# Sharing the per-tile edge add between VectorE and GpSimd in the edge pipeline

A Trainium2 kernel in raw Bass, reviewed for correctness before it was run.

## The reference

~~~python
import numpy as np
import jax
import jax.numpy as jnp
def _softmax(x, axis=-1):
    return jax.nn.softmax(x, axis=axis)
def _gelu(x):
    return jax.nn.gelu(x, approximate=True)
def _silu(x):
    return jax.nn.silu(x)
def _sigmoid(x):
    return jax.nn.sigmoid(x)
def _layernorm(x, axis=-1, eps=1e-05):
    m = jnp.mean(x, axis=axis, keepdims=True)
    v = jnp.var(x, axis=axis, keepdims=True)
    return (x - m) / jnp.sqrt(v + eps)
def _scatter_add(tgt, idx, src, axis=0):
    return tgt.at[idx].add(src)
def _segment_sum(src, seg, n):
    return jax.ops.segment_sum(src, seg, n)
kernel_name = 'mk_gnn_preln_d1_gnn_r32_5e6e5a'
def setup_inputs(seed: int=0):
    np.random.seed(seed)
    _w = jnp.asarray
    def _rec_inputs():
        import jax
        import jax.numpy as jnp
        _gk = jax.random.key(seed)
        x = -0.0003713 + 1 * jax.random.normal(jax.random.fold_in(_gk, 1), (50000, 256), jnp.float32)
        src = jax.random.randint(jax.random.fold_in(_gk, 2), (25000,), 0, 50000, jnp.int32)
        dst = jnp.minimum((50000 * jax.random.uniform(jax.random.fold_in(_gk, 3), (25000,)) ** 2.0).astype(jnp.int32), 49999)
        _o = jnp.argsort(dst, stable=True)
        src = src[_o]
        dst = dst[_o]
        edge_attr_256 = -6.47781e-05 + 0.999943 * jax.random.normal(jax.random.fold_in(_gk, 12), (25000, 256), jnp.float32)
        return (x, src, dst, edge_attr_256)
    x, src, dst, edge_attr_256 = _rec_inputs()
    def _L0_gnn_setup():
        import jax, jax.numpy as jnp
        import numpy as np
        N_NODES = 50000
        N_EDGES = 25000
        DIM2 = 256
        N_TYPES = 256
        N_HEADS = 4
        TEMP = 1.0
        key = jax.random.key(seed)
        ks = jax.random.split(key, 8)
        src_embedding = jax.random.normal(ks[0], (N_NODES, DIM2), jnp.float32)
        edge_embedding = jax.random.normal(ks[1], (N_EDGES, DIM2), jnp.float32)
        src_idx = jax.random.randint(ks[2], (N_EDGES,), 0, N_NODES)
        dst_idx = jax.random.randint(ks[3], (N_EDGES,), 0, N_NODES)
        W_fc = jax.random.normal(ks[4], (N_TYPES, DIM2), jnp.float32) / np.sqrt(DIM2)
        b_fc = jnp.zeros((N_TYPES,), jnp.float32)
        Q = jax.random.normal(ks[5], (N_HEADS, N_TYPES), jnp.float32) / np.sqrt(N_TYPES)
        Wg = jax.random.normal(ks[6], (N_HEADS, N_TYPES), jnp.float32) / np.sqrt(N_TYPES)
        bg = jnp.zeros((N_HEADS,), jnp.float32)
        return {'src_embedding': src_embedding, 'edge_embedding': edge_embedding, 'W_fc': W_fc, 'b_fc': b_fc, 'Q': Q, 'Wg': Wg, 'bg': bg, 'src_idx': src_idx, 'dst_idx': dst_idx}
    _L0_gnn_all = _L0_gnn_setup()
    _L0_gnn_in = {k: v for k, v in _L0_gnn_all.items() if k in ('W_fc', 'b_fc', 'Q', 'Wg', 'bg')}
    del _L0_gnn_all
    return {'x': x, 'src': src, 'dst': dst, 'edge_attr_256': edge_attr_256, 'L0_gnn_W_fc': _L0_gnn_in['W_fc'], 'L0_gnn_b_fc': _L0_gnn_in['b_fc'], 'L0_gnn_Q': _L0_gnn_in['Q'], 'L0_gnn_Wg': _L0_gnn_in['Wg'], 'L0_gnn_bg': _L0_gnn_in['bg']}
def reference(x, src, dst, edge_attr_256, L0_gnn_W_fc, L0_gnn_b_fc, L0_gnn_Q, L0_gnn_Wg, L0_gnn_bg):
    import jax
    import jax.numpy as jnp
    def _L0_gnn_ref(src_embedding, edge_embedding, W_fc, b_fc, Q, Wg, bg, src_idx, dst_idx):
        import jax, jax.numpy as jnp
        import numpy as np
        N_NODES = 50000
        N_EDGES = 25000
        DIM2 = 256
        N_TYPES = 256
        N_HEADS = 4
        TEMP = 1.0
        msg = jax.nn.relu(src_embedding[src_idx] + edge_embedding)
        p = msg @ W_fc.T + b_fc
        scores = p @ Q.T / TEMP
        smax = jax.ops.segment_max(scores, dst_idx, num_segments=N_NODES)
        smax = jnp.where(jnp.isfinite(smax), smax, 0.0)
        w = jnp.exp(scores - smax[dst_idx])
        denom = jax.ops.segment_sum(w, dst_idx, num_segments=N_NODES)
        alpha = w / jnp.maximum(denom[dst_idx], 1e-09)
        pooled = jnp.stack([jax.ops.segment_sum(alpha[:, h:h + 1] * p, dst_idx, num_segments=N_NODES) for h in range(N_HEADS)], axis=1)
        deg = jax.ops.segment_sum(jnp.ones((p.shape[0],), p.dtype), dst_idx, num_segments=N_NODES)
        mean_p = jax.ops.segment_sum(p, dst_idx, num_segments=N_NODES) / jnp.maximum(deg, 1.0)[:, None]
        gate = jax.nn.softmax(mean_p @ Wg.T + bg, axis=-1)
        predict = jax.nn.sigmoid(jnp.einsum('nh,nht->nt', gate, pooled))
        return predict
    h = jnp.maximum(_layernorm(x, axis=-1), 0.0)
    x = x + _L0_gnn_ref(h, edge_attr_256, L0_gnn_W_fc, L0_gnn_b_fc, L0_gnn_Q, L0_gnn_Wg, L0_gnn_bg, src, dst)
    return x
_drawn_inputs = setup_inputs
def setup_inputs(seed=0):
    import zlib
    import numpy as np
    out = dict(_drawn_inputs(seed))
    spreads = {'L0_gnn_b_fc': (0.0, 0.737), 'L0_gnn_bg': (0.0, 0.8)}
    factors = {'L0_gnn_Q': 6.237, 'L0_gnn_Wg': 8.0}
    for name, (base, spread) in spreads.items():
        noise = np.random.default_rng([zlib.crc32(name.encode()), seed]).standard_normal(out[name].shape)
        drawn = base * np.exp(spread * noise) if base else spread * noise
        out[name] = jnp.asarray(drawn.astype(out[name].dtype))
    for name, factor in factors.items():
        out[name] = (out[name] * factor).astype(out[name].dtype)
    return out
~~~

## The kernel before

This version passed the check below.

Parts that the change does not touch are left out, as marked.

~~~python
from contextlib import ExitStack
import concourse.bass as bass
from concourse import mybir
F32 = mybir.dt.float32
I32 = mybir.dt.int32
ALU = mybir.AluOpType
ACT = mybir.ActivationFunctionType
AX = mybir.AxisListType
P = 128
BIG = 1.0e30
LN_EPS = 1e-5
BODY = 16
ADD_LAG, TURN_LAG, RELU_LAG, MUL_LAG, OUT_LAG = 1, 2, 3, 4, 6
def gnn_layer(nc, x, src, dst, edge_attr, w_fc, b_fc, q_w, g_w, b_g, out):
    N, D = x.shape
    E = src.shape[0]
    T = w_fc.shape[0]
    H = q_w.shape[0]
    K = 2 * H
    C = 2 * H + 1
    KD, KT = D // P, T // P
    TILES = -(-E // P)
    LAST = E - (TILES - 1) * P
    BLK = -(-TILES // P)
    TP = BLK * P
    NODES = -(-N // P)
    NP1 = NODES + 1
    PAD = 1 << 16
    SHIFT = P.bit_length() - 1
    NT = T + K
    RING = 124
    QUADS = -(-TILES // 4)
    STAGE = 8
    SPILL = TILES - RING - STAGE
    BEHIND = 12
    AHEAD_OF_PE = 36
    FIRST = 8
    TAIL = 16
    PARTS, PART = 4, 147
    COLS = PARTS * PART
    COUNT_ROW = 96
    TURNS_IN = (0, 1, 6)
    assert RING % 4 == 0 and SPILL % STAGE == 0 and SPILL <= RING and TILES % 4 == 0
    LN_GROUPS = ([(t, 1) for t in (0, 1)] + [(t, 2) for t in (2, 4, 6)] + [(t, 4) for t in range(8, TILES - 8, 4)]
                 + [(t, 2) for t in range(TILES - 8, TILES - 2, 2)] + [(t, 1) for t in (TILES - 2, TILES - 1)])
    LN_GROUP_OF = [g for g, (t0, n) in enumerate(LN_GROUPS) for _ in range(n)]
    MEASURED_IN = ([-3, -2, -1, -1, 0, 1, 2, 3, 4, 4, 5, 5] + [t - 6 for t in range(12, TILES - 8)]
                   + [TILES - 12, TILES - 11] + [t - 4 for t in range(TILES - 6, TILES - 2)]
                   + [t - 3 for t in (TILES - 2, TILES - 1)])
    COLLECTED_IN = [MEASURED_IN[t0 + n - 1] for t0, n in LN_GROUPS]
    assert len(LN_GROUP_OF) == len(MEASURED_IN) == TILES and MEASURED_IN == sorted(MEASURED_IN)
    assert all(c + 2 < t0 + 1 for c, (t0, n) in zip(COLLECTED_IN, LN_GROUPS))
    GROUP = 4
    GROUPS = -(-NODES // GROUP)
    STEPS = TILES + NODES - 1
    AHEAD = 12
    HALF = AHEAD // 2
    TURNS = STEPS // AHEAD
    NEEDS = STEPS // HALF
    WORDS = 2 * HALF
    HALVES = -(-STEPS // HALF)
    THREES = -(-(N // (GROUP * P)) // 3)
    POS = 12
    SLOTS = POS // 4
    assert STEPS % HALF and HALF % 3 == 0 and STEPS + AHEAD < 1024 and GROUPS < 128 and POS <= 16
    assert all((j * 683) >> 13 == j // POS for j in range(NODES))
    assert COLS == HALVES * HALF and TILES - P <= COUNT_ROW and THREES * 3 <= P
    FULL = N // (GROUP * P)
    assert GROUPS == FULL + 1 and FULL % 2 == 1
    LAST_WHOLE = (N - FULL * GROUP * P) // P
    XS, YS = 4, 4
    PERIOD = 12
    ROUNDS = FULL // PERIOD
    BY_POOL = (0,)
    assert FULL % 4 == 1 and (FULL - 1) % 4 in BY_POOL
    assert PERIOD % SLOTS == 0 and PERIOD % XS == 0 and LAST_WHOLE == 2 and N % P and FULL % PERIOD == 1
    scratch = nc.dram_tensor("p_spill", [SPILL // 4 * P, 4 * T], F32).ap()
    words_out = nc.dram_tensor("words", [P, 16], I32).ap()
    with ExitStack() as ctx:
        def sb(name, shape, dt=F32):
            return ctx.enter_context(nc.sbuf_tensor(name, shape, dt))
        def sem(name):
            return ctx.enter_context(nc.semaphore(name))
        bank = ctx.enter_context(nc.psum_tensor("bank", [P, 8, 512], F32))
# ... lines 85 to 97 left out
        zero = sb("zero", [P, 1])
        stats = sb("stats", [P, BODY, 6])
        mv = sb("mv", [P, BODY, 2])
        rstd = sb("rstd", [P, BODY])
        negmr = sb("negmr", [P, BODY])
        eps = sb("eps", [P, 1])
        bg_b = sb("bg_b", [P, H])
# ... lines 105 to 117 left out
        o = 0
        xg = arena[:, o:o + BODY * D].rearrange("p (t d) -> p t d", d=D); o += BODY * D
        ea = arena[:, o:o + BODY * D].rearrange("p (t d) -> p t d", d=D); o += BODY * D
        u = arena[:, o:o + 4 * D].rearrange("p (t d) -> p t d", d=D); o += 4 * D
        msg_t = arena[:, o:o + 4 * D].rearrange("p (t c e) -> p t c e", c=KD, e=P); o += 4 * D
        assert o <= 10240
        RW = BLK * P
# ... lines 125 to 128 left out
        def small(base, o, *dims):
# ... lines 130 to 134 left out
            if len(dims) > 1:
                flat_ = flat_.rearrange("p (" + " ".join(names) + ") -> p " + " ".join(names),
                                        **{k: d for k, d in zip(names[1:], dims[1:])})
            return flat_, o + n
        far_m, o = small(arena, o, BLK, 2, H)
        m_all, o = small(arena, o, BLK, 2, H)
# ... lines 141 to 204 left out
        need_n = tab[0:HALVES, o:o + 1]; o += 1
        done_k = tab[0:THREES, o:o + 3]; o += 3
        low_k, high_k = tab[0:THREES, o:o + 1], tab[0:THREES, o + 1:o + 2]; o += 2
        step_of = tab[:, o:o + BLK]; o += BLK
        assert o <= 48
        o = 16
        words = tab_i[:, 0:16]
        step_nj = tab_i[0:HALVES, o:o + HALF]; o += HALF
        floor_nj = tab_i[0:HALVES, o:o + HALF]; o += HALF
        end_k = tab_i[0:THREES, o:o + 3]; o += 3
        need_i = tab_i[0:HALVES, o:o + 1]; o += 1
        low_i, high_i = tab_i[0:THREES, o:o + 1], tab_i[0:THREES, o + 1:o + 2]; o += 2
        assert o <= 48
        pads_set = sem("pads_set")
        tile_0_in = sem("tile_0_in")
        first_in, src_in, dst_in, later_in = sem("first_in"), sem("src_in"), sem("dst_in"), sem("later_in")
        w_in, b_in = sem("w_in"), sem("b_in")
        const_set = sem("const_set")
        src_f32, src_turned, idx_ready = sem("src_f32"), sem("src_turned"), sem("idx_ready")
        w_turned, qg_turned, q_t_ready = sem("w_turned"), sem("qg_turned"), sem("q_t_ready")
        wq_done, w_ready = sem("wq_done"), sem("w_ready")
        table_step, table_summed, rows_copied = sem("table_step"), sem("table_summed"), sem("rows_copied")
        words_stored, words_in = sem("words_stored"), sem("words_in")
        dve_step, pool_step = sem("dve_step"), sem("pool_step")
        node_step = sem("node_step")
        sums_ready, mean_ready, selected = sem("sums_ready"), sem("mean_ready"), sem("selected")
        gain_ready, by_first_done = sem("gain_ready"), sem("by_first_done")
        gathered = [sem(f"gathered{k}") for k in range(BODY)]
        ea_in = [sem(f"ea_in{k}") for k in range(4)]
        stats_done, mv_done = sem("stats_done"), sem("mv_done")
        std_done, rstd_done, norm_ready = sem("std_done"), sem("rstd_done"), sem("norm_ready")
        ln_done, added, turned, relu_done = sem("ln_done"), sem("added"), sem("turned"), sem("relu_done")
        multiplied, p_out, padded = sem("multiplied"), sem("p_out"), sem("padded")
        spilled = [sem("spilled0"), sem("spilled1")]
        next_in = sem("next_in")
        rows_turned, rows_read = sem("rows_turned"), sem("rows_read")
        keep_turned, keep_set = sem("keep_turned"), sem("keep_set")
        ends_ready, ends_turned = sem("ends_ready"), sem("ends_turned")
        chain_ready, chain_turned = sem("chain_ready"), sem("chain_turned")
        diff_ready, exp_done = sem("diff_ready"), sem("exp_done")
        c_ready, wgt_summed, wgt_ready = sem("c_ready"), sem("wgt_summed"), sem("wgt_ready")
        spread_ready, stepped = sem("spread_ready"), sem("stepped")
        p_ready, zeroed = sem("p_ready"), sem("zeroed")
        reloaded = [sem("reloaded0"), sem("reloaded1")]
        sig_done, summed, last_summed = sem("sig_done"), sem("summed"), sem("last_summed")
        x_in = [sem(f"x_in{k}") for k in range(XS)]
        x_pool = [sem(f"x_pool{k}") for k in range(XS)]
        stored = [sem(f"stored{k}") for k in range(YS)]
        def rows_of(t):
            return LAST if t == TILES - 1 else P
        def x_row(t):
            return p_keep[0:rows_of(t), t, :] if t < RING else xg[0:rows_of(t), t % BODY, :]
        bound_by_shape = "the slot is below RING + STAGE and the place below POS by how the table is made"
        block = ctx.enter_context(nc.Block())
        @block.sync
        def _(sp):
            for half in range(2):
                sp.sem_inc(spilled[half], 16)
            ea_rows = edge_attr[0:(TILES - 1) * P, :].rearrange("(t p) d -> p t d", p=P)
            def load_ea(quad):
                if quad >= 4:
                    sp.wait_ge(added, 4 * quad - BODY + 4)
                to = ea[:, 4 * (quad % 4):4 * (quad % 4) + 4, :]
                if quad < QUADS - 1:
                    sp.dma_start(to, ea_rows[:, 4 * quad:4 * quad + 4, :]).then_inc(ea_in[quad % 4], 16)
                else:
                    sp.dma_start(to[:, 0:3, :], ea_rows[:, 4 * quad:4 * quad + 3, :]).then_inc(ea_in[quad % 4], 16)
                    sp.dma_start(to[0:LAST, 3, :], edge_attr[(TILES - 1) * P:E, :]).then_inc(ea_in[quad % 4], 16)
            def spill(n4):
                half = (n4 // 4) % 2
                sp.wait_ge(p_out, (RING + n4 + 4) // 2)
                sp.dma_start(scratch[n4 // 4 * P:(n4 // 4 + 1) * P, :],
                             p_keep[:, RING + 4 * half:RING + 4 * half + 4, :].rearrange("p t d -> p (t d)")
                             ).then_inc(spilled[half], 16)
            whole = (TILES - 1) * P
            def load_tiles(tile, dram, e0, done_):
                n = (whole - e0) // P - P
                sp.dma_start(tile[:, 0, :], dram[e0:e0 + P * P].rearrange("(t e) -> t e", e=P)).then_inc(done_, 16)
                sp.dma_start(tile[0:n, 1, :], dram[e0 + P * P:whole].rearrange("(t e) -> t e", e=P)).then_inc(done_, 16)
                sp.dma_start(tile[n:n + 1, 1, 0:LAST], dram[whole:E].rearrange("(t e) -> t e", t=1)).then_inc(done_, 16)
            with nc.allow_non_contiguous_dma(reason="the indices of the first tiles, turned, once"):
                sp.dma_start(idx[:, 0:1], src[0:P].rearrange("(t e) -> e t", e=P)).then_inc(tile_0_in, 16)
                sp.dma_start(idx[:, 1:FIRST], src[P:FIRST * P].rearrange("(t e) -> e t", e=P)).then_inc(first_in, 16)
            sp.wait_ge(pads_set, 1)
            load_tiles(src_i, src, 0, src_in)
            load_ea(0)
            load_ea(1)
            sp.wait_ge(pads_set, 2)
            load_tiles(dst_i, dst, 0, dst_in)
            load_ea(2)
            sp.wait_ge(pads_set, 3)
# ... lines 296 to 298 left out
            with nc.allow_non_contiguous_dma(reason="one node for each tile, twice, once"):
# ... lines 300 to 304 left out
                sp.dma_start(next_i[TILES - 2 - P:TILES - 1 - P, 1, 1:2],
                             dst[whole:whole + 1].rearrange("(t e) -> t e", e=1)).then_inc(next_in, 16)
            for quad in range(4, QUADS):
                if quad == 18:
                    sp.wait_ge(table_step, 40)
                    sp.dma_start(words_out, words).then_inc(words_stored, 16)
                if quad == 21:
                    sp.wait_ge(words_stored, 16)
                    with nc.allow_non_contiguous_dma(reason="words of a table, once"):
# ... lines 314 to 319 left out
                        sp.dma_start(free_of[:, 0:SPILL], words_out[0:SPILL, 14:15].rearrange("t o -> o t")
                                     ).then_inc(words_in, 16)
                load_ea(quad)
                n4 = 4 * quad - RING - BEHIND
                if 0 <= n4 < SPILL:
                    spill(n4)
# ... lines 326 to 331 left out
            sp.sem_inc(p_ready, RING)
            def reload(quad, half):
                steps = sp.value_load(free_of[:, bass.ds(4 * quad + 3, 1)], min_val=AHEAD + 1, max_val=STEPS + AHEAD)
                sp.wait_ge(stepped, steps)
                sp.dma_start(p_keep[:, bass.ds(4 * quad, 4), :].rearrange("p t d -> p (t d)"),
                             scratch[bass.ds(quad * P, P), :]).then_inc(reloaded[half], 16)
            reload(0, 0)
            reload(1, 1)
# ... lines 340 to 351 left out
        def _(pool):
            pool.memset(ident[:, :], 0.0).then_inc(pool_step, 1)
            pool.wait_ge(pool_step, 1)
            pool.affine_select(out=ident[:, :], in_=ident[:, :], compare_op=ALU.not_equal, fill=1.0, base=0,
                               pattern=[[-1, P]], channel_multiplier=1).then_inc(const_set, 1)
            pool.memset(ones[:, :], 1.0).then_inc(const_set, 1)
            pool.iota(tile_i[:, :], pattern=[[P, BLK]], base=0, channel_multiplier=1).then_inc(const_set, 1)
            pool.memset(eps[:, :], LN_EPS).then_inc(const_set, 1)
            pool.memset(zero[:, :], 0.0).then_inc(const_set, 1)
            pool.iota(step_nj, pattern=[[1, HALF]], base=0, channel_multiplier=HALF).then_inc(const_set, 1)
            pool.iota(end_k, pattern=[[GROUP, 3]], base=GROUP + AHEAD, channel_multiplier=3 * GROUP).then_inc(const_set, 1)
            pool.iota(column[:, :], pattern=[[1, P]], base=0, channel_multiplier=0).then_inc(const_set, 1)
            pool.iota(count_i, pattern=[[1, COLS]], base=0, channel_multiplier=0).then_inc(const_set, 1)
            pool.memset(logits[:, TILES - 1:TP, :], 0.0).then_inc(const_set, 1)
            pool.wait_ge(tile_0_in, 16)
            for t in range(TILES):
                k = t % BODY
                if t == 1:
                    pool.wait_ge(first_in, 16)
                if t == FIRST:
                    pool.wait_ge(idx_ready, 1)
                if t == RING - TAIL:
                    pool.wait_ge(table_summed, PARTS + 3)
                if t >= BODY:
                    pool.wait_ge(gathered[k], 16 * (t // BODY))
                if t >= AHEAD_OF_PE:
                    pool.wait_ge(multiplied, t - AHEAD_OF_PE + 1)
                if t >= RING + BODY:
                    pool.wait_ge(ln_done, t - BODY + 1)
                pool.indirect_dma_start(out=x_row(t), out_offset=None, in_=x,
                                        in_offset=bass.IndirectOffsetOnAxis(ap=idx[0:rows_of(t), t:t + 1], axis=0),
                                        ).then_inc(gathered[k], 16)
            sums = tot[:, 0:H, :]
            pool.wait_ge(ends_ready, 2)
            pool.tensor_scalar(sums, sums, 1e-9, None, ALU.max).then_inc(sums_ready, 1)
            pool.wait_ge(mean_ready, 1)
            pool.wait_ge(sums_ready, 1)
            pool.tensor_tensor(tot[:, 4:6, :], pair(sums)[:, :, 0, :], pair(sums)[:, :, 1, :], ALU.mult).then_inc(sums_ready, 1)
            pool.wait_ge(sums_ready, 2)
            pool.tensor_tensor(tot[:, 6, :], tot[:, 4, :], tot[:, 5, :], ALU.mult).then_inc(sums_ready, 1)
            pool.wait_ge(rows_copied, PARTS + 2)
            pool.wait_ge(chain_turned, 2)
            for b in range(BLK):
                pool.tensor_scalar(sel_1[:, b, :], step_tile[:, :], tile_f[:, b:b + 1], None, ALU.is_equal
                                   ).then_inc(selected, 1)
            pool.wait_ge(gain_ready, 1)
            by_head = lambda a: a.rearrange("p h (b e) -> p h b e", b=BLK)
            gain_of = gain[:, :, 0, :].rearrange("p b h -> p h b").unsqueeze(3).broadcast_to([P, H, BLK, P])
            pool.tensor_tensor(by_head(sums), by_head(w_run), gain_of, ALU.mult).then_inc(by_first_done, 1)
            pool.wait_ge(by_first_done, 1)
            pool.tensor_tensor(tot[:, 0:2, :], tot[:, 0:2, :], tot[:, 2:4, :], ALU.add).then_inc(by_first_done, 1)
            pool.wait_ge(by_first_done, 2)
            pool.tensor_tensor(tot[:, 0, :], tot[:, 0, :], tot[:, 1, :], ALU.add).then_inc(by_first_done, 1)
            x_later = x[0:FULL * GROUP * P, :].rearrange("(t p) d -> p t d", p=P)
            def add_four(g0, first, more):
                for slot in range(4):
                    pool.wait_ge(sig_done, g0 + slot + 1)
                    if first or slot not in BY_POOL:
                        pool.wait_ge(x_in[slot], g0 * 4 + 16)
                    else:
                        pool.wait_ge(x_pool[slot], g0 * 4)
                    pool.tensor_tensor(yout[:, slot, :, :], yout[:, slot, :, :], xin[:, slot, :, :],
# ... lines 414 to 423 left out
        def _(act):
            def normalize(t):
                m, n = t % BODY, rows_of(t)
                act.wait_ge(norm_ready, LN_GROUP_OF[t] + 1)
                if t >= 4:
                    act.wait_ge(turned, t - 4 + 1)
                nc.scalar.activation(u[0:n, t % 4, :], x_row(t), ACT.Relu, bias=negmr[0:n, m:m + 1],
                                     scale=rstd[0:n, m:m + 1]).then_inc(ln_done, 1)
            def relu(t):
                n = rows_of(t)
# ... lines 434 to 439 left out
            def root(g):
                (t, n), m = LN_GROUPS[g], LN_GROUPS[g][0] % BODY
                act.wait_ge(mv_done, t + n)
                nc.scalar.activation(rstd[:, m:m + n], mv[:, m:m + n, 1], ACT.Sqrt, bias=eps[:, 0:1]).then_inc(std_done, 1)
# ... lines 444 to 475 left out
            def load_x(g, slot):
                act.dma_start(xin[:, slot, :, :], x_rows[:, bass.ds(g * GROUP, GROUP), :]).then_inc(x_in[slot], 16)
            act.wait_ge(ln_done, TILES)
            for g in range(XS):
                load_x(g, g)
# ... lines 481 to 509 left out
            def places(z, n):
                return bank[:, 2 * z:2 * z + 2, :].rearrange("p b (h t) -> p (b h) t", h=2)[:, 0:n, :]
            def sigmoid(g, k, steps):
                act.wait_ge(stepped, steps)
                nc.scalar.activation(yout[:, k % YS, :, :], places(k % SLOTS, GROUP), ACT.Sigmoid).then_inc(sig_done, 1)
            def steps_of(three):
                word = act.value_load(done_of[:, bass.ds(three, 1)], min_val=0, max_val=(1 << 30) - 1)
                return word & 1023, (word >> 10) & 1023, word >> 20
            def store(g, slot):
                act.wait_ge(summed, g + 1)
# ... lines 520 to 524 left out
            for k in range(PERIOD):
# ... lines 526 to 532 left out
                if k:
                    store(k - 1, (k - 1) % YS)
                if k + 3 >= XS and (k + 3) % XS not in BY_POOL:
                    load_x(k + 3, (k + 3) % XS)
            with act.Fori(1, ROUNDS - 1) as r:
                for k in range(PERIOD):
# ... lines 539 to 545 left out
                    store(g - 1, (k - 1) % YS)
                    if (k + 3) % XS not in BY_POOL:
                        load_x(g + 3, (k + 3) % XS)
            for g in range((ROUNDS - 1) * PERIOD, FULL):
# ... lines 550 to 556 left out
                store(g - 1, (g - 1) % YS)
                if g + 3 < FULL and (g + 3) % XS not in BY_POOL:
                    load_x(g + 3, (g + 3) % XS)
                elif g + 3 == FULL:
# ... lines 561 to 573 left out
            for k in range(YS):
                act.wait_ge(stored[k], 16 * len(range(k, GROUPS, YS)) + (16 if k == slot else 0))
        @block.tensor
        def _(pe):
            pe.wait_ge(const_set, 10)
            pe.wait_ge(src_f32, 1)
            for b in range(BLK):
                last = nc.tensor.transpose(bank[:, 6, b * P:(b + 1) * P], src_f[:, b, :], ident[:, :])
            last.then_inc(src_turned, 1)
            pe.wait_ge(w_in, 48)
            for c in range(KD):
                for t in range(KT):
# ... lines 586 to 591 left out
            last.then_inc(qg_turned, 1)
            pe.wait_ge(q_t_ready, 1)
            pe.wait_ge(b_in, 48)
            for c in range(KD + 1):
                for t in range(KT):
                    lhs = b_col[:, t:t + 1].broadcast_to([P, P]) if c == KD else w_nat[:, t, c * P:(c + 1) * P]
                    last = nc.tensor.matmul(bank[:, 4, c * K:(c + 1) * K], lhs, q_t[:, t, :],
                                            start=(t == 0), stop=(t == KT - 1))
            last.then_inc(wq_done, 1)
            rows_in_block = (P, COUNT_ROW)
            def sum_small():
                pe.wait_ge(table_step, 13)
                for j in range(HALF):
                    for b in range(BLK):
                        n = rows_in_block[b]
                        nc.tensor.matmul(bank[0:HALVES, 7, j:j + 1], after[0:n, b, j:COLS:HALF], ones[0:n, 0:1],
                                         start=(b == 0), stop=(b == BLK - 1))
                for i in range(3):
                    for b in range(BLK):
                        nc.tensor.matmul(bank[0:THREES, 7, HALF + i:HALF + i + 1], ended[:, b, i:3 * THREES:3],
                                         ones[:, 0:1], start=(b == 0), stop=(b == BLK - 1))
                nc.tensor.matmul(bank[:, 7, HALF + 3:HALF + 4], dst_f[:, 0, :], ident[:, 0:1],
                                 start=True, stop=True).then_inc(table_summed, 1)
            def sum_rel(part):
                if part:
                    pe.wait_ge(rows_copied, part)
                else:
                    pe.wait_ge(table_step, 16)
                for b in range(BLK):
                    n = (P, COUNT_ROW + 1)[b]
                    last = nc.tensor.matmul(bank[:, 7, 0:PART], change[0:n, b, :],
                                            after[0:n, b, part * PART:(part + 1) * PART],
                                            start=(b == 0), stop=(b == BLK - 1))
                last.then_inc(table_summed, 1)
            def sum_tiles(half):
                pe.wait_ge(rows_copied, PARTS + half)
                for b in range(BLK):
                    n = rows_in_block[b]
                    last = nc.tensor.matmul(bank[:, 7, 0:2 * PART], ones[0:n, :],
                                            after[0:n, b, half * 2 * PART:(half + 1) * 2 * PART],
                                            start=(b == 0), stop=(b == BLK - 1))
                last.then_inc(table_summed, 1)
            def turn(t):
                n = rows_of(t)
                pe.wait_ge(added, t + 1)
                if t >= len(TURNS_IN):
                    pe.wait_ge(relu_done, t - len(TURNS_IN) + 1)
                for c in range(KD):
                    last = nc.tensor.transpose(bank[:, TURNS_IN[t % len(TURNS_IN)], c * P:c * P + n],
                                               u[0:n, t % 4, c * P:(c + 1) * P], ident[0:n, 0:n])
                last.then_inc(turned, 1)
            def multiply(t):
                n = rows_of(t)
                pe.wait_ge(relu_done, t + 1)
                if t >= 4:
                    pe.wait_ge(p_out, (t - 4) // 2 + 1)
                for c in range(KD):
                    last = nc.tensor.matmul(bank[0:n, 2 + t % 4, 0:NT], msg_t[:, t % 4, c, 0:n], w_all[:, c, :],
                                            start=(c == 0), stop=(c == KD - 1))
                last.then_inc(multiplied, 1)
            pe.wait_ge(idx_ready, 1)
            for k in range(TILES + MUL_LAG):
                if 0 <= k - TURN_LAG < TILES:
                    turn(k - TURN_LAG)
                if k == MUL_LAG:
                    pe.wait_ge(w_ready, 1)
                if 0 <= k - MUL_LAG:
                    multiply(k - MUL_LAG)
                if k == 20:
                    sum_small()
                elif k == 32:
                    sum_rel(0)
                elif k == 36:
                    sum_rel(1)
# ... lines 666 to 671 left out
                elif k == 52:
                    sum_tiles(1)
            pe.wait_ge(p_out, TILES // 2)
            for k in range(K):
                for b in range(BLK):
# ... lines 677 to 680 left out
            def turn_ends(cols, m, b0):
                for side in range(2):
                    for b in range(BLK):
                        last = nc.tensor.transpose(bank[0:m, b0, side * TP + b * P:side * TP + (b + 1) * P],
                                                   cols(b, side), ident[:, :])
                return last
            def turn_chain(m, count):
                pe.wait_ge(chain_ready, count)
                for b in range(BLK):
                    for side in range(2):
# ... lines 691 to 694 left out
            edge_of = lambda b, side: b * P + (P - 1) * side
            pe.wait_ge(node_step, 8)
            turn_ends(lambda b, side: keep_cols[:, b, side, :], C, 5).then_inc(keep_turned, 1)
            pe.wait_ge(ends_ready, 1)
            turn_ends(lambda b, side: top[:, :, edge_of(b, side)], H, 6).then_inc(ends_turned, 1)
            turn_chain(H, 1)
            pe.wait_ge(ends_ready, 2)
            turn_ends(lambda b, side: own[:, b, side, :], C, 6).then_inc(ends_turned, 1)
            turn_chain(C, 2)
            pe.wait_ge(selected, BLK)
            pe.wait_ge(c_ready, 1)
            c_of = lambda b: run[:, 8, b * P:(b + 1) * P]
            for n, o, cols in ((7, 2 * P, slice(0, P)), (6, 0, slice(P, STEPS))):
# ... lines 708 to 713 left out
            def steps(half, s0, k0, n, apart=3):
# ... lines 715 to 717 left out
                for k in range(n):
                    if k % apart == 0:
                        pe.wait_ge(spread_ready, s0 + k0 + min(k + apart, n))
                    p_at = nc.s_assert_within(words[k], 0, (RING + STAGE - 1) * T,
                                              skip_runtime_bounds_check_because=bound_by_shape)
                    place = nc.s_assert_within(words[HALF + k], 0, (POS - 1) * T,
                                               skip_runtime_bounds_check_because=bound_by_shape)
                    nc.tensor.matmul(places[:, bass.ds(place, T)], spread[:, k0 + k, :], p_rows[:, bass.ds(p_at, T)],
                                     start=False, stop=True, skip_group_check=True).then_inc(stepped, 1)
            pe.wait_ge(words_in, 64)
            pe.sem_inc(stepped, AHEAD)
            steps(0, 0, 0, HALF, 1)
            steps(1, 0, HALF, HALF)
            with pe.Fori(1, TURNS) as turn:
                for h in range(2):
                    steps(2 * turn + h, turn * AHEAD, h * HALF, HALF)
# ... lines 734 to 737 left out
        def _(dve):
# ... lines 739 to 936 left out
            def measure(t):
                m, n = t % BODY, rows_of(t)
                dve.wait_ge(gathered[m], 16 * (t // BODY) + 16)
                v.bn_stats(stats[0:n, m, :], x_row(t)).then_inc(stats_done, 1)
            def add_edge(t):
                n, q = rows_of(t), (t // 4) % 4
                dve.wait_ge(ln_done, t + 1)
                dve.wait_ge(ea_in[q], 16 * (t // BODY) + 16 + (16 if t // 4 == QUADS - 1 else 0))
                v.tensor_tensor(u[0:n, t % 4, :], u[0:n, t % 4, :], ea[0:n, t % BODY, :], ALU.add).then_inc(added, 1)
            def evict_two(t):
                b = 2 + t % 4
                if t < RING:
                    slot = t
                else:
                    slot = RING + (t - RING) % STAGE
                    if t >= RING + STAGE:
                        dve.wait_ge(spilled[(slot - RING) // 4], 16 * ((t - RING) // STAGE) + 16)
                if t + 2 < TILES:
                    dve.wait_ge(multiplied, t + 2)
                    v.tensor_tensor(logits[:, t:t + 2, :], bank[:, b:b + 2, T:NT],
                                    bias[:, T:NT].unsqueeze(1).broadcast_to([P, 2, K]), ALU.add)
                    v.tensor_tensor(p_keep[:, slot:slot + 2, :], bank[:, b:b + 2, 0:T],
                                    bias[:, 0:T].unsqueeze(1).broadcast_to([P, 2, T]), ALU.add).then_inc(p_out, 1)
                else:
                    v.memset(p_keep[:, slot + 1, :], 0.0).then_inc(padded, 1)
                    dve.wait_ge(multiplied, t + 2)
                    v.tensor_tensor(logits[:, t, :], bank[:, b, T:NT], bias[:, T:NT], ALU.add)
                    v.tensor_tensor(logits[0:LAST, t + 1, :], bank[0:LAST, b + 1, T:NT], bias[0:LAST, T:NT], ALU.add)
                    v.tensor_tensor(p_keep[:, slot, :], bank[:, b, 0:T], bias[:, 0:T], ALU.add)
                    dve.wait_ge(padded, 1)
                    v.tensor_tensor(p_keep[0:LAST, slot + 1, :], bank[0:LAST, b + 1, 0:T], bias[0:LAST, 0:T], ALU.add
                                    ).then_inc(p_out, 1)
            def collect(g):
                t, n = LN_GROUPS[g]
                dve.wait_ge(stats_done, t + n)
                for a in range(t, t + n):
                    rows, m = rows_of(a), a % BODY
                    v.bn_aggr(mv[0:rows, m, :], stats[0:rows, m, :]).then_inc(mv_done, 1)
            def invert(g):
                (t, n), m = LN_GROUPS[g], LN_GROUPS[g][0] % BODY
                dve.wait_ge(std_done, g + 1)
                v.reciprocal(rstd[:, m:m + n], rstd[:, m:m + n]).then_inc(rstd_done, 1)
                dve.wait_ge(rstd_done, g + 1)
                v.scalar_tensor_tensor(negmr[:, m:m + n], mv[:, m:m + n, 0], -1.0, rstd[:, m:m + n],
                                       ALU.mult, ALU.mult).then_inc(norm_ready, 1)
            for k in range(MEASURED_IN[0], TILES + OUT_LAG):
                if 0 <= k - ADD_LAG < TILES:
                    add_edge(k - ADD_LAG)
                if k % 2 and 0 <= k - OUT_LAG - 1 < TILES:
                    evict_two(k - OUT_LAG - 1)
                for g in range(len(LN_GROUPS)):
                    if COLLECTED_IN[g] == k - 2:
                        invert(g)
                for t in range(TILES):
                    if MEASURED_IN[t] == k:
                        measure(t)
                for g in range(len(LN_GROUPS)):
                    if COLLECTED_IN[g] == k:
                        collect(g)
                if k == 0:
                    finish_weights()
                table_work(k)
                node_work(k)
            dve.wait_ge(turned, TILES)
            dve.wait_ge(multiplied, TILES)
            row = lambda k: bank[:, k // 2, (k % 2) * RW:(k % 2 + 1) * RW]
            at_ends = lambda a, k: a.rearrange("p k (b e) -> p b e k", b=BLK)[:, :, 0:P:P - 1, 0:k]
            swap = lambda a: a[:, :, ::-1, :]
            dve.wait_ge(node_step, 23)
            for n in range(H):
                if n % 2 == 0:
                    dve.wait_ge(rows_turned, n // 2 + 1)
                ins = v.tensor_tensor_scan(w_run[:, n, :], neg_same, row(n), 0.0, ALU.add, ALU.max)
            then(ins)
            dve.wait_ge(rows_turned, 3)
            for n in range(H):
# ... lines 1013 to 1045 left out
            for n in range(K):
                ins = v.tensor_tensor_scan(tot[:, n, ::-1], same_next[:, ::-1], run[:, n, ::-1], 0.0,
                                           ALU.mult, ALU.max if n < H else ALU.add)
            then(ins)
            dve.wait_ge(exp_done, 2)
# ... lines 1051 to 1096 left out
            for h in range(H):
                for b in range(BLK):
                    w_of, g_of, by_last = w_of_tile(b, h), gain[:, b, 1, h:h + 1], run[:, 5, b * P:(b + 1) * P]
                    if h == 0:
                        ins = v.tensor_scalar(by_last, w_of, g_of, None, ALU.mult)
                    else:
                        ins = v.scalar_tensor_tensor(by_last, w_of, g_of, by_last, ALU.mult, ALU.add)
                then(ins)
# ... lines 1105 to 1114 left out
            def need_word(n):
                return dve.value_load(needs_of[:, bass.ds(n, 1)], min_val=257, max_val=(1 << 15) - 1)
            def need(n):
                word = need_word(n)
# ... lines 1119 to 1154 left out
_INS = ['x', 'src', 'dst', 'edge_attr_256', 'L0_gnn_W_fc', 'L0_gnn_b_fc', 'L0_gnn_Q', 'L0_gnn_Wg', 'L0_gnn_bg']
_OUTS = [((50000, 256), 'float32')]
def kernel(**inputs):
# ... lines 1158 to 1163 left out
    for name in _INS:
        a = _np.ascontiguousarray(inputs[name])
        arrays[f"in_{name}_dram"] = a
        args.append(nc.dram_tensor(f"in_{name}_dram", a.shape, _mybir.dt.from_np(a.dtype), kind="ExternalInput").ap())
    for i, (shape, dtype) in enumerate(_OUTS):
        dt = _mybir.dt.from_np(_np.dtype(dtype))
        args.append(nc.dram_tensor(f"out_{i}_dram", shape, dt, kind="ExternalOutput").ap())
    gnn_layer(nc, *args)
    r = _run(nc, [arrays], core_ids=[0])
    return r.results[0]["out_0_dram"]
~~~

## The change

The add of the edge attributes to the normalized rows is taken off VectorE for every third tile in the middle of the edge loop and given to GpSimd, which otherwise only issues the gathers there. GpSimd performs each such add twenty tiles behind the gather it has just issued. A second semaphore, `added_by_pool`, counts its adds. The consumers (the transposes and the edge-attribute loads) wait on whichever of the two counts covers the tiles they need.

~~~diff
--- before.py
+++ after.py
@@ -38,8 +38,9 @@
     TAIL = 16
     PARTS, PART = 4, 147
     COLS = PARTS * PART
     COUNT_ROW = 96
+    ADD_BEHIND = 20
     TURNS_IN = (0, 1, 6)
     assert RING % 4 == 0 and SPILL % STAGE == 0 and SPILL <= RING and TILES % 4 == 0
     LN_GROUPS = ([(t, 1) for t in (0, 1)] + [(t, 2) for t in (2, 4, 6)] + [(t, 4) for t in range(8, TILES - 8, 4)]
                  + [(t, 2) for t in range(TILES - 8, TILES - 2, 2)] + [(t, 1) for t in (TILES - 2, TILES - 1)])
@@ -230,8 +231,9 @@
         sums_ready, mean_ready, selected = sem("sums_ready"), sem("mean_ready"), sem("selected")
         gain_ready, by_first_done = sem("gain_ready"), sem("by_first_done")
         gathered = [sem(f"gathered{k}") for k in range(BODY)]
         ea_in = [sem(f"ea_in{k}") for k in range(4)]
+        added_by_pool = sem("added_by_pool")
         stats_done, mv_done = sem("stats_done"), sem("mv_done")
         std_done, rstd_done, norm_ready = sem("std_done"), sem("rstd_done"), sem("norm_ready")
         ln_done, added, turned, relu_done = sem("ln_done"), sem("added"), sem("turned"), sem("relu_done")
         multiplied, p_out, padded = sem("multiplied"), sem("p_out"), sem("padded")
@@ -251,8 +253,15 @@
         x_pool = [sem(f"x_pool{k}") for k in range(XS)]
         stored = [sem(f"stored{k}") for k in range(YS)]
         def rows_of(t):
             return LAST if t == TILES - 1 else P
+        def by_pool(t):
+            return 18 <= t < TILES - ADD_BEHIND - 8 and t % 3 == 0
+        POOL_BEFORE = [sum(by_pool(a) for a in range(n)) for n in range(TILES + 1)]
+        def wait_added(engine, n):
+            engine.wait_ge(added, n - POOL_BEFORE[n])
+            if POOL_BEFORE[n]:
+                engine.wait_ge(added_by_pool, POOL_BEFORE[n])
         def x_row(t):
             return p_keep[0:rows_of(t), t, :] if t < RING else xg[0:rows_of(t), t % BODY, :]
         bound_by_shape = "the slot is below RING + STAGE and the place below POS by how the table is made"
         block = ctx.enter_context(nc.Block())
@@ -262,9 +271,9 @@
                 sp.sem_inc(spilled[half], 16)
             ea_rows = edge_attr[0:(TILES - 1) * P, :].rearrange("(t p) d -> p t d", p=P)
             def load_ea(quad):
                 if quad >= 4:
-                    sp.wait_ge(added, 4 * quad - BODY + 4)
+                    wait_added(sp, 4 * quad - BODY + 4)
                 to = ea[:, 4 * (quad % 4):4 * (quad % 4) + 4, :]
                 if quad < QUADS - 1:
                     sp.dma_start(to, ea_rows[:, 4 * quad:4 * quad + 4, :]).then_inc(ea_in[quad % 4], 16)
                 else:
@@ -380,8 +389,15 @@
                     pool.wait_ge(ln_done, t - BODY + 1)
                 pool.indirect_dma_start(out=x_row(t), out_offset=None, in_=x,
                                         in_offset=bass.IndirectOffsetOnAxis(ap=idx[0:rows_of(t), t:t + 1], axis=0),
                                         ).then_inc(gathered[k], 16)
+                a = t - ADD_BEHIND
+                if by_pool(a):
+                    q = (a // 4) % 4
+                    pool.wait_ge(ea_in[q], 16 * (a // BODY) + 16)
+                    pool.wait_ge(ln_done, a + 1)
+                    pool.tensor_tensor(u[:, a % 4, :], u[:, a % 4, :], ea[:, a % BODY, :], ALU.add
+                                       ).then_inc(added_by_pool, 1)
             sums = tot[:, 0:H, :]
             pool.wait_ge(ends_ready, 2)
             pool.tensor_scalar(sums, sums, 1e-9, None, ALU.max).then_inc(sums_ready, 1)
             pool.wait_ge(mean_ready, 1)
@@ -632,9 +648,12 @@
                                             start=(b == 0), stop=(b == BLK - 1))
                 last.then_inc(table_summed, 1)
             def turn(t):
                 n = rows_of(t)
-                pe.wait_ge(added, t + 1)
+                if by_pool(t):
+                    pe.wait_ge(added_by_pool, POOL_BEFORE[t + 1])
+                else:
+                    pe.wait_ge(added, t + 1 - POOL_BEFORE[t + 1])
                 if t >= len(TURNS_IN):
                     pe.wait_ge(relu_done, t - len(TURNS_IN) + 1)
                 for c in range(KD):
                     last = nc.tensor.transpose(bank[:, TURNS_IN[t % len(TURNS_IN)], c * P:c * P + n],
@@ -979,9 +998,9 @@
                 dve.wait_ge(rstd_done, g + 1)
                 v.scalar_tensor_tensor(negmr[:, m:m + n], mv[:, m:m + n, 0], -1.0, rstd[:, m:m + n],
                                        ALU.mult, ALU.mult).then_inc(norm_ready, 1)
             for k in range(MEASURED_IN[0], TILES + OUT_LAG):
-                if 0 <= k - ADD_LAG < TILES:
+                if 0 <= k - ADD_LAG < TILES and not by_pool(k - ADD_LAG):
                     add_edge(k - ADD_LAG)
                 if k % 2 and 0 <= k - OUT_LAG - 1 < TILES:
                     evict_two(k - OUT_LAG - 1)
                 for g in range(len(LN_GROUPS)):
~~~

## The check

The check is the build for the chip, then a run in the instruction-level simulator with its race detector on. The run must end, and the outputs must be finite and agree with the reference within bounds. The ways it can end:

A. it passes
B. a data race: two accesses to the same memory (SBUF, PSUM or DRAM) that nothing orders, a PSUM bank conflict among them
C. a semaphore race: a wait that different increments can meet, or an increment or clear that is not ordered with a wait and can change what the wait sees
D. deadlock or hang: instructions wait on each other for ever, whether the build finds the cycle, the simulator stops, or the run times out
E. NaN or inf turns up in an output or on the way
F. wrong values: finite, but they differ from the reference by more than the check allows
G. a read of memory that was never written or still holds another tile's data, or an access out of bounds
H. the build refuses the kernel: no space, an operand or instruction that the hardware rules do not allow, or a check of the builder such as low-precision accumulation
I. the chip stops the program with an error

## The review, before the run

Constants: E = 25000 gives TILES = 196 and LAST = 40. RING = 124, BODY = 16 and ADD_BEHIND = 20. `by_pool(t)` holds for multiples of 3 from 18 to 165.

**Order on the Pool queue (least trusted place).** In trip `t` Pool first performs the waits for gather `t`, then issues the gather, then adds tile `a = t - 20`. The gather's waits must therefore never depend on the add of tile `t - 20` or of a later Pool tile.

- `pool.wait_ge(multiplied, t - AHEAD_OF_PE + 1)` needs tile `t - 36` multiplied. That tile's add was issued 16 trips earlier, so this is safe.
- `pool.wait_ge(gathered[k], 16 * (t // BODY))` needs gather `t - 16` only. Safe.
- `pool.wait_ge(table_summed, PARTS + 3)` at t = 108 needs PE past its k = 52, hence turns up to about tile 50. Pool has already added up to tile 87. Safe.
- `if t >= RING + BODY: pool.wait_ge(ln_done, t - BODY + 1)` starts at t = 140 and needs tile `t - 16` normalized. `normalize` reuses one of four `u` slots and has `act.wait_ge(turned, t - 4 + 1)`. So normalizing tile `t - 16` needs tile `t - 20` turned, and that is exactly tile `a`.

With numbers at t = 140:
- Pool waits for `ln_done >= 125`, which includes tile 124.
- `normalize(124)` waits for `turned >= 121`, which includes tile 120.
- 120 is a multiple of 3 inside the range, so `turn(120)` takes the new branch `pe.wait_ge(added_by_pool, POOL_BEFORE[t + 1])`. POOL_BEFORE[121] is 35 (18, 21, ..., 120).
- Pool has made 34 adds. The last was tile 117, in trip 137.
- The 35th add is tile 120, in trip 140, after the wait on which Pool stands.

The cycle is Pool (before gather 140) → ScalarE `normalize(124)` → TensorE `turn(120)` → Pool add 120. `ln_done` stays at 124, `turned` at 120 and `added_by_pool` at 34. VectorE then stops in `add_edge(124)`, which needs `ln_done >= 125`. No other shown line increments these semaphores. Both `act.wait_ge(ln_done, TILES)` and `dve.wait_ge(turned, TILES)` confirm one increment per tile.

Before the change `turn(120)` needed only VectorE's add, so Pool's wait was harmless. Below t = 140 the `ln_done` wait on the gather is absent, so the pipeline runs normally until then.

**Race on `u`.** Pool's add waits for `ln_done >= a + 1`, so ScalarE's write is complete. PE waits for the add's own increment. The next writer of the slot, `normalize(a + 4)`, waits for `turned`. Ordered.

**Race on `ea`.** Pool waits for `ea_in[q] >= 16 * (a // BODY) + 16`, the same count VectorE uses away from the last quad. The last quad's second load is irrelevant since a <= 165. `load_ea` reloads a slot after `wait_added(sp, 4 * quad - BODY + 4)`, which now checks both counts. Ordered.

**Counts.** VectorE skips exactly the `by_pool` tiles. `added` for a VectorE tile t is `t + 1 - POOL_BEFORE[t + 1]`, which is exact. Each counter has one in-order producer, so two different increments cannot satisfy the same wait. Every Pool tile up to 165 is reached, since 165 + 20 = 185 < 196.

**Pool to Pool.** The add is partition by partition on a slot ScalarE wrote, and it reads nothing an earlier Pool instruction wrote. The Trainium skill's "GPSIMD Engine Reference" warns about reading partitions another core wrote, and that case does not arise here.

**Shapes and rules.** All Pool tiles have 128 rows. Both operands are fp32 in SBUF, and `tensor_tensor` is already used on Pool elsewhere. The values are the same sums, so numerics are unchanged.

**Arena reuse after the loop.** `dve.wait_ge(turned, TILES)` covers Pool's reads through PE's wait on `added_by_pool`.

Everything except the Pool order closes. The hang comes well before any output is produced.

Chances: A 2%, B 1%, C 1%, D 94%, E 0.5%, F 0.5%, G 0.5%, H 0.5%, I 0%.

Forecast: D

## The result

The version deadlocked.

~~~text
DeadlockException: Deadlock detected!
simulate(): machine quiescent with 5 timeline(s) still parked — deadlock:
  core 0 I-1135: parked on SemWait { wait: SyncWait { sync_type: semaphore, id: 156, ant_name: Some("ln_done"), wait_mode: sem_ge_imm, wait_value: Some(125), wait_reg: None }, receive_overhead_ns: 8 }
  core 0 I-173: parked on SemWait { wait: SyncWait { sync_type: semaphore, id: 150, ant_name: Some("added_by_pool"), wait_mode: sem_ge_imm, wait_value: Some(36), wait_reg: None }, receive_overhead_ns: 0 }
  core 0 I-2417: parked on SemWait { wait: SyncWait { sync_type: semaphore, id: 158, ant_name: Some("turned"), wait_mode: sem_ge_imm, wait_value: Some(121), wait_reg: None }, receive_overhead_ns: 4 }
  core 0 I-4594: parked on SemWait { wait: SyncWait { sync_type: semaphore, id: 150, ant_name: Some("added_by_pool"), wait_mode: sem_ge_imm, wait_value: Some(35), wait_reg: None }, receive_overhead_ns: 12 }
  core 0 I-6898: parked on SemWait { wait: SyncWait { sync_type: semaphore, id: 156, ant_name: Some("ln_done"), wait_mode: sem_ge_imm, wait_value: Some(125), wait_reg: None }, receive_overhead_ns: 11 }
  Core 0: PE waits for PL, PL waits for ACT, ACT waits for PE.
  The program has branches, so an instruction said to be still to come may never run.
  Core 0: PE is stuck at I-4594 (EventSemaphore, just before kernel.py:659): added_by_pool (Sem150) is 34 and must be >= 35. PL I-1139 (TensorTensor, kernel.py:398) would add 1, but comes 3 instructions after I-1135, where PL is stuck; 15 more instructions would add to it.
  Core 0: PL is stuck at I-1135 (RegisterMove, just before kernel.py:390): ln_done (Sem156) is 124 and must be >= 125. ACT I-2421 (Activation, kernel.py:446) would add 1, but comes 3 instructions after I-2417, where ACT is stuck; 71 more instructions would add to it.
  Core 0: ACT is stuck at I-2417 (EventSemaphore, just before kernel.py:453): turned (Sem158) is 120 and must be >= 121. PE I-4596 (Matmult, kernel.py:659) would add 1, but comes 2 instructions after I-4594, where PE is stuck; 75 more instructions would add to it.
  Core 0: SP is stuck at I-173 (DMACopy, kernel.py:278): added_by_pool (Sem150) is 34 and must be >= 36. PL I-1139 (TensorTensor, kernel.py:398) would add 1, but comes 3 instructions after I-1135, where PL is stuck; 15 more instructions would add to it.
  Core 0: DVE is stuck at I-6898 (EventSemaphore, just before kernel.py:964): ln_done (Sem156) is 124 and must be >= 125. ACT I-2421 (Activation, kernel.py:446) would add 1, but comes 3 instructions after I-2417, where ACT is stuck; 71 more instructions would add to it.
~~~

## The repair

A later version passed the same check. Against the failing version:

~~~diff
--- before.py
+++ after.py
@@ -33,19 +33,19 @@
     STAGE = 8
     SPILL = TILES - RING - STAGE
     BEHIND = 12
     AHEAD_OF_PE = 36
     FIRST = 8
     TAIL = 16
     PARTS, PART = 4, 147
     COLS = PARTS * PART
     COUNT_ROW = 96
-    ADD_BEHIND = 20
+    ADD_BEHIND = 16
     TURNS_IN = (0, 1, 6)
     assert RING % 4 == 0 and SPILL % STAGE == 0 and SPILL <= RING and TILES % 4 == 0
     LN_GROUPS = ([(t, 1) for t in (0, 1)] + [(t, 2) for t in (2, 4, 6)] + [(t, 4) for t in range(8, TILES - 8, 4)]
                  + [(t, 2) for t in range(TILES - 8, TILES - 2, 2)] + [(t, 1) for t in (TILES - 2, TILES - 1)])
     LN_GROUP_OF = [g for g, (t0, n) in enumerate(LN_GROUPS) for _ in range(n)]
     MEASURED_IN = ([-3, -2, -1, -1, 0, 1, 2, 3, 4, 4, 5, 5] + [t - 6 for t in range(12, TILES - 8)]
                    + [TILES - 12, TILES - 11] + [t - 4 for t in range(TILES - 6, TILES - 2)]
                    + [t - 3 for t in (TILES - 2, TILES - 1)])
     COLLECTED_IN = [MEASURED_IN[t0 + n - 1] for t0, n in LN_GROUPS]
~~~

## Why

**The lines.** The Pool loop makes its waits for gather `t`, issues the gather, and only then runs the new code:

- before the gather: `if t >= RING + BODY: pool.wait_ge(ln_done, t - BODY + 1)`, printed in the unchanged part with its condition one line above
- after the gather: `a = t - ADD_BEHIND`, then the add on `u[:, a % 4, :]` with `.then_inc(added_by_pool, 1)`

With `ADD_BEHIND = 20`, trip `t` adds tile `t - 20` after waiting for tile `t - 16` to be normalized. The buffer `u` has four slots, so `normalize` has `act.wait_ge(turned, t - 4 + 1)`. Normalizing tile `t - 16` therefore needs tile `t - 20` turned. When `by_pool` holds for that tile, the turn needs the add that Pool has not yet reached.

**First trip with the wait.** RING + BODY is 124 + 16 = 140. Each waiter and its holder, in code order:

1. Pool, trip 140: `ln_done >= 125` stands before gather 140. The add of tile 120 stands after that gather, in the same trip.
2. ScalarE, `normalize(124)`: `turned >= 121` stands before the activation that takes `ln_done` to 125. In the run ScalarE was already parked a little earlier in its queue, at a wait for the same count just before kernel.py:453. By the diff's line offsets that line lies in the left-out body of `relu`, while 446 is the activation in `normalize`, so the wait is most likely that of `relu(120)`. The tile it needs is the same.
3. TensorE, `turn(120)`: 120 is a multiple of 3 in the range, and POOL_BEFORE[121] counts 18, 21, ..., 120, which is 35. `added_by_pool >= 35` stands before the transposes that take `turned` to 121.

Pool made its 34th add, tile 117, in trip 137. So Pool waits for ScalarE, ScalarE for TensorE, and TensorE for an add that lies behind Pool's own wait.

The message shows each number: `ln_done (Sem156) is 124 and must be >= 125`, `turned (Sem158) is 120 and must be >= 121`, `added_by_pool (Sem150) is 34 and must be >= 35`. It puts Pool's add 3 instructions after the stuck one. The "15 more" adds are tiles 123 to 165 in steps of 3.

**The other two engines are victims.** VectorE skips tile 123 and stops in `add_edge(124)` at `ln_done >= 125`. SP stops in `load_ea(34)`: `wait_added(sp, 124)` needs POOL_BEFORE[124] = 36 Pool adds.

Trips below 140 have no `ln_done` wait before the gather. The add's own wait there is for tile `t - 20`, which needs tile `t - 24` turned, and any Pool add of that tile was made four trips earlier.

**The repair.** Its one changed line, `ADD_BEHIND = 16`, removes the cycle. Trip `t` still waits for tile `t - 16` before the gather, and so for the turn of tile `t - 20`. A Pool add of that tile now belongs to trip `t - 4`. The add's own wait, `pool.wait_ge(ln_done, a + 1)`, asks for `t - 15`, the same value as the gather's wait. This cures the order of events. The slot-reuse wait, the gather's wait and the code that makes the split counts are all unchanged.

The constant also sets the upper bound in `by_pool`: the range now ends before 196 - 16 - 8 = 172. Tiles 168 and 171 join Pool, 52 adds in place of 50, the last in trip 187. This has no part in the cure.

By the same arithmetic a distance of 17 to 19 would also put the add of tile `t - 20` before trip `t`; not run. The failing run never reached an output, so it says nothing about that version's values. The effect on speed is not shown.

## On a chip

Yes: the code makes three in-order instruction streams wait on one another's semaphores in a closed ring, so a chip would hang until the execute times out. The Trainium skill's "Debugging Trainium Hangs" lists an unsatisfiable set of semaphore waits as a cause of kernel-level hangs; no chip run is shown.

## The review in hindsight

The review was right, and its ring of engines and counts is the one the tool printed. The one difference is that ScalarE was parked on that count just before line 453, in the left-out body of `relu`, ahead of the equal wait in `normalize(124)`. The deciding step was to state the rule "The gather's waits must therefore never depend on the add of tile `t - 20` or of a later Pool tile" and test the waits on `multiplied`, `gathered`, `table_summed` and `ln_done` before the gather against it, one by one. That singled out the `ln_done` wait. Reading `normalize` then showed a reach of exactly four tiles, and 16 + 4 met `ADD_BEHIND = 20`. Working trip 140 with numbers gave 125, 121 and 35, all of which the message repeats.

Two small gaps remain. It named VectorE's stop in `add_edge(124)` but not SP's, though the `wait_added` line it quoted gives 36 for n = 124. It also declared trips below 140 normal because the gather's wait is absent, without checking the add's own `pool.wait_ge(ln_done, a + 1)`. That wait is harmless, since it reaches back only to the turn of tile `t - 24`, but the step was left out.

## What to carry to other kernels

When work is moved onto an engine that already runs an in-order loop, list every wait that stands ahead of the new work in the same trip and follow each back through the other engines. If one of them leads to the new work itself, the engine waits for its own future. Add the hidden reach of small rings to the distance: here a wait on tile `t - 16` plus a four-slot buffer reached tile `t - 20`. Check conditional waits at the first trip where they switch on, because earlier trips can run cleanly.
